# A change to a kernel

A Trainium2 kernel in raw Bass. Each change is traced through the code before it is run; then its result is given, and at the end why.

## The inputs

From the reference program:

~~~python
kernel_name = 'mk_xattn_seq_d1_seqx_r4_1e631f'
~~~

The reference program's inputs, by name, type and shape:

~~~text
x: float32 [32, 256, 256]
ctx_768: float32 [32, 256, 192]
L0_xattn_ln1_g: float32 [256]
L0_xattn_ln1_b: float32 [256]
L0_xattn_ln2_g: float32 [256]
L0_xattn_ln2_b: float32 [256]
L0_xattn_ln3_g: float32 [256]
L0_xattn_ln3_b: float32 [256]
L0_xattn_sa_wq: float32 [256, 1024]
L0_xattn_sa_wk: float32 [256, 1024]
L0_xattn_sa_wv: float32 [256, 1024]
L0_xattn_sa_wo: float32 [1024, 256]
L0_xattn_sa_bo: float32 [256]
L0_xattn_ca_wq: float32 [256, 1024]
L0_xattn_ca_wk: float32 [192, 1024]
L0_xattn_ca_wv: float32 [192, 1024]
L0_xattn_ca_wo: float32 [1024, 256]
L0_xattn_ca_bo: float32 [256]
L0_xattn_ff_w1: float32 [256, 2048]
L0_xattn_ff_b1: float32 [2048]
L0_xattn_ff_w2: float32 [1024, 256]
L0_xattn_ff_b2: float32 [256]
~~~

## The kernel

This version passes the check below. Parts that the changes do not touch are left out, as marked.

~~~python
from contextlib import ExitStack
from concourse import mybir
F32 = mybir.dt.float32
F32R = mybir.dt.float32r
ALU = mybir.AluOpType
ACT = mybir.ActivationFunctionType
AX_X = mybir.AxisListType.X
P = 128
D = 256
DK = D // P
S = 256
IT = S // P
H = 16
DH = 64
# ... lines 15 to 20 stand in the diff
NB = P // BLK
ROWS = 2 * IT
BANKS = 3
MOVES = 16 * NB * NB
STAGES = 4
EPS = 1e-5
SCALE = DH ** -0.5
DFF = 4 * D
FT = DFF // P
WCOLS = 2048
FILL, START, STEADY, LAST, DRAIN = ("nxt",), ("cur", "nxt"), ("prv", "cur", "nxt"), ("prv", "cur"), ("prv",)
LEFT, RIGHT = slice(0, DH), slice(DH, 2 * DH)
STEP_UNITS = (
# ... lines 34 to 38 left out
ORDER = [user for step in STEP_UNITS for user in step]
# ... lines 40 to 42 left out
def user_before(t, unit, batches):
    place = [u for u, _ in ORDER].index(unit)
    if not isinstance(t, int):
        place -= BANKS
        u, part = ORDER[place]
        return u, batch_of(t - 1 if place < 0 else t, part)
    while t >= -1:
# ... lines 50 to 52 left out
        u, part = ORDER[place]
# ... lines 54 to 56 left out
def attended(t, n, parts):
    part, step = ("prv", n + 2) if n < 2 else ("cur", n - 2)
    return (batch_of(t, part), step) if part in parts else None
def attended_before(t, n, parts):
    if n:
        return attended(t, n - 1, parts)
    return (t - 1, 1) if "prv" in parts else None
def moved(t, n, parts):
    if n:
        return (t, n - 1) if "cur" in parts else None
    return (t - 1, STEPS - 1) if "prv" in parts else None
def two_steps_before(b, n):
    return (b, n - 2) if n >= 2 else (b - 1, n + 2)
def batch_of(t, part):
    return t - 1 if part == "prv" else t if part == "cur" else t + 1
def at_least(eng, sem, value):
# ... lines 73 to 79 stand in the diff
            iteration(t + i if i else t, STEADY, (1 + i) % 2)
    for t in (batches - 3, batches - 2):
        iteration(t, STEADY, t % 2)
    iteration(batches - 1, LAST, 1)
    iteration(batches, DRAIN, 0)
PIECES = (("qk", 0), ("v", 0), ("qk", 2), ("qk", 4), ("v", 1), ("qk", 6), ("wo", 0), ("wo", 1))
# ... lines 86 to 97 left out
def block_kernel(nc, x, ctx, ln1_g, ln1_b, ln2_g, ln2_b, ln3_g, ln3_b, sa_wq, sa_wk, sa_wv, sa_wo, sa_bo,
                 ca_wq, ca_wk, ca_wv, ca_wo, ca_bo, ff_w1, ff_b1, ff_w2, ff_b2, out):
    B = x.shape[0]
    DC = ca_wk.shape[0]
    stack = ExitStack()
    with stack:
# ... lines 104 to 107 left out
        def sem(name):
            return stack.enter_context(nc.semaphore(name))
        x_sa = nc.dram_tensor("x_sa_dram", (B, S, D), F32).ap()
        x_ca = nc.dram_tensor("x_ca_dram", (B, S, D), F32).ap()
        rows_t = nc.dram_tensor("rows_t_dram", (D, S), F32).ap()
        s_ps = psum("s_ps", [P, 2, 2, IT * S])
        unit_ps = psum("unit_ps", [P, BANKS, 2 * S])
        o_ps = psum("o_ps", [P, 2, S])
        w_hi = sb("w_hi", [P, 4, WCOLS], F32R)
        w_lo = sb("w_lo", [P, 4, WCOLS], F32R)
        w_stage = sb("w_stage", [P, STAGES, WCOLS])
        ln_gain = sb("ln_gain", [P, 3, DK])
        ln_bias = sb("ln_bias", [P, 3, DK])
        b1_col = sb("b1_col", [P, 2 * FT])
        out_bias = sb("out_bias", [P, 3, D])
        ident = sb("ident", [P, P])
# ... lines 124 to 126 left out
        x_n = sb("x_n", [P, IT, D])
        ctx_in = sb("ctx_in", [P, DK, S])
        x_res = sb("x_res", [P, IT, D])
# ... lines 130 to 138 left out
        hT = sb("hT", [P, DK, S])
        hT_hi = sb("hT_hi", [P, 2, DK, S], F32R)
# ... lines 141 to 150 left out
        hid = probs[:, 0, 0:2, :]
        a_hi = sb("a_hi", [P, PAIRS, S], F32R)
        a_lo = sb("a_lo", [P, PAIRS, S], F32R)
        gate = probs[:, 1, 0:2, :]
        row_blocks = blocks[:, 0, 0, 0:2, :].rearrange("p a (e r) -> p (a e) r", r=IT * BLK)
        rows_in = pT[:, 0, 0, 0:DK, :]
        PARAMS = 16 * 8
        const_ready = sem("const_ready")
        ident_zero = sem("ident_zero")
        norm_ld = sem("norm_ld")
        param_ld = sem("param_ld")
        piece_ld = [sem(f"piece_ld{i}") for i in range(len(PIECES))]
        ca_ld = sem("ca_ld")
        ff_ld = [sem(f"ff_ld{i}") for i in range(3)]
        w_hi_done = sem("w_hi_done")
# ... lines 166 to 171 stand in the diff
                self.res_ld = sem(f"{name}_res_ld")
                self.stored = sem(f"{name}_stored")
                self.bn_done = sem(f"{name}_bn_done")
                self.stats_done = sem(f"{name}_stats_done")
                self.eps_done = sem(f"{name}_eps_done")
                self.rstd_ready = sem(f"{name}_rstd_ready")
                self.ln_done = sem(f"{name}_ln_done")
                self.x_full = sem(f"{name}_x_full")
# ... lines 180 to 182 left out
                self.x_hi = sem(f"{name}_x_hi")
                self.x_lo = sem(f"{name}_x_lo")
                self.xrb_done = sem(f"{name}_xrb_done")
# ... lines 186 to 241 left out
        ca = Pass("ca", 1, x_sa, x_ca, True, (ca_wq, ca_wk, ca_wv, ca_wo), B, 4)
        at = Attention("at")
        ff = FeedForwardPass("ff", 2, x_ca)
        SCALES = (SCALE, 1.0, 1.0, 1.0)
        TOTAL = 2 * B
        def pass_of(b, home):
            return home if not isinstance(b, int) else sa if b < B else ca
        def over_attention(eng, iteration):
# ... lines 250 to 275 left out
        def lo_first(t, n):
            return placed(t, n, {(-1, 1): [0], (-1, 3): [1, 2], (0, 0): [3], (0, 1): [4]}, {})
        def lo_last(t, n):
            return placed(t, n, {(0, 1): [5], (0, 2): [6], (0, 3): [7]},
                          {(-1, 1): [0], (-1, 2): [1, 2], (-1, 3): [3], (0, 0): [4], (0, 1): [5], (0, 3): [6], (1, 1): [7]})
        def by_blocks(t, parts):
# ... lines 282 to 289 stand in the diff
            return (at, pass_of(t + 1, home), t + 1) if "nxt" in parts else None
        def tiles(a):
            return a.rearrange("(i p) d -> p i d", p=P)
        def f32(a):
            return a.bitcast(F32)
# ... lines 295 to 299 left out
        def _(sp):
            def load_piece(i):
                for slot in columns(PIECES[i])[0]:
# ... lines 303 to 308 left out
                    else:
                        sp.dma_start(columns_of(w_stage, PIECES[i], slot), w[:, :, cols]).then_inc(piece_ld[i], 16)
            def load_cross_weight(slot):
                w = ca.weights[slot]
                sp.wait_ge(w_lo_done, len(PIECES))
                if w.shape[0] == DC:
                    last = slice(DA, 2 * DA)
# ... lines 316 to 329 left out
            def load_rows(b, rows):
                normalised, stored = in_register(b), in_register(16 * (b + B + 1))
                sp.wait_ge(ff.ln_done, normalised)
                sp.wait_ge(at.stored, stored)
                sp.dma_start(x_ln[:], rows).then_inc(ff.x_ld, 16)
# ... lines 335 to 339 left out
            def load_rows_transposed(b):
                stored, shifted = in_register(16 * NB * (b - 1)), in_register(b)
# ... lines 342 to 347 left out
            def move_blocks(b, n, home):
# ... lines 349 to 357 left out
            def attention_iteration(t, parts, home):
                if "nxt" in parts and (ph := pass_of(t + 1, home)).has_ctx:
                    load_context(ph, t + 1)
                for n in range(STEPS):
                    if n == 3 and "prv" in parts:
                        ph = pass_of(t - 1, home)
                        sp.wait_ge(at.wo_done, 2 * t)
                        sp.dma_start(tiles(ph.x_to[t - 1 - ph.first]), x_out[:]).then_inc(at.stored, 16)
                    if "cur" in parts:
                        ph = pass_of(t, home)
                        move_blocks(t, n, home)
                        if n == 1:
                            at_least(sp, at.xrb_done, t)
                            sp.dma_start(x_res[:], tiles(ph.x_in[t - ph.first])).then_inc(at.res_ld, 16)
                    if isinstance(t, int) and t == 1:
# ... lines 373 to 378 stand in the diff
                load_piece(i)
            load_norm(sp, 1, ln2_g, ln2_b, param_ld)
            load_norm(sp, 2, ln3_g, ln3_b, param_ld)
            sp.dma_start(b1_col[:], ff_b1.rearrange("(k p) -> p k", p=P),
                         allow_slow_non_contiguous=True).then_inc(param_ld, 16)
            for i, b in enumerate((sa_bo, ca_bo, ff_b2)):
# ... lines 385 to 403 stand in the diff
            sp.wait_ge(ff.stored, 16 * B)
        @block.tensor
        def _(pe):
            def three(a_hi, a_lo, b_hi, b_lo):
                return [(a_hi, b_hi), (a_hi, b_lo), (a_lo, b_hi)]
            def product(dst, terms, start=True, stop=True):
                for n, (a, b) in enumerate(terms):
                    last = nc.tensor.matmul(dst, a, b, start=start and n == 0, stop=stop and n == len(terms) - 1)
                return last
            def scores(t, m):
# ... lines 414 to 418 left out
                for it in range(IT):
                    rows = slice(it * P, (it + 1) * P)
                    for n, (q, k) in enumerate(((qk_hi, qk_hi), (qk_hi, qk_lo), (qk_lo, qk_hi))):
                        for hd, part in enumerate((LEFT, RIGHT)):
                            last = nc.tensor.matmul(s_ps[:, m % 2, hd, it * S:(it + 1) * S], q[part, r, 0, rows],
                                                    k[part, r, 1, :], start=n == 0, stop=n == 2)
                last.then_inc(at.s_full, 1)
            def attend(b, n, home):
# ... lines 427 to 429 left out
                for i in range(2):
                    p = pT[:, n % 2, i, :, :].rearrange("p a (j h i c) -> p j h i a c", j=IT, h=2, i=IT)
                    for jt in range(IT):
                        for hd, part in enumerate((LEFT, RIGHT)):
                            last = nc.tensor.matmul(o_ps[part, i, :], v_f[:, jt, 2 * (2 * n + i) + hd, :], p[:, jt, hd],
# ... lines 435 to 445 left out
            def run_unit(t, home, unit, part):
# ... lines 447 to 462 left out
                elif unit[0] == "v":
# ... lines 464 to 468 left out
                    product(bank, [(h, w) for w, h in projection(2, cols, ph.kv, rows)]).then_inc(at.v_full, 1)
                elif unit[0] == "wo":
                    half = unit[1]
                    if first:
                        pe.wait_ge(w_lo_done, ph.pieces_before + PIECES.index(("wo", half)) + 1)
                    pe.wait_ge(at.a_lo_done, b * STEPS + 2 * half + 2)
                    for it in range(IT):
                        rows = slice(it * P, (it + 1) * P)
                        last = product(bank[:, it * D:(it + 1) * D],
                                       [term for m in range(half * HALF, (half + 1) * HALF)
                                        for term in three(a_hi[:, m, rows], a_lo[:, m, rows], w_hi[:, 3, m * D:(m + 1) * D],
                                                          w_lo[:, 3, m * D:(m + 1) * D])])
                    last.then_inc(at.wo_full, 1)
                else:
                    pe.wait_ge(at.ln_done, b + 1)
                    for k in range(DK):
                        for it in range(IT):
# ... lines 486 to 503 stand in the diff
                    pe.wait_ge(ff.x_lo, t + 1)
                at_least(pe, ff.hid_done, g - 3)
                for half in range(2):
                    cols = slice(half * DFF + m * P, half * DFF + (m + 1) * P)
                    last = product(s_ps[:, m % 4 // 2, m % 2, half * S:(half + 1) * S],
                                   [term for k in range(DK) for term in three(w_hi[:, k, cols], w_lo[:, k, cols],
                                                                              hT_hi[:, parity, k, :], hT_lo[:, parity, k, :])])
                last.then_inc(ff.p_full, 1)
            def down(b, m):
                pe.wait_ge(ff.u_lo, b * FT + m + 1)
                if m == 0:
                    at_least(pe, ff.y_done, IT * b)
                for it, bank in enumerate((unit_ps[:, 0, :], unit_ps[:, 1, :])):
                    rows = slice(it * P, (it + 1) * P)
                    last = product(bank[:, 0:D], three(a_hi[:, m, rows], a_lo[:, m, rows],
                                                       w_hi[:, 2, m * D:(m + 1) * D], w_lo[:, 2, m * D:(m + 1) * D]),
# ... lines 520 to 547 stand in the diff
            def split_piece(p):
                i = p % len(PIECES)
                act.wait_ge(piece_ld[i], 16 * len(columns(PIECES[i])[0]))
                if p >= len(PIECES):
                    act.wait_ge(ca_ld, 16 * 8)
                    kind, j = PIECES[i]
                    if kind == "qk":
                        act.wait_ge(at.qk_full, (B - 1) * PAIRS + j + 2)
                    elif kind == "v":
                        act.wait_ge(at.v_full, 4 * (B - 1) + 2 * j + 2)
# ... lines 558 to 563 left out
            def split_ff_weight(k):
                act.wait_ge(ff_ld[k], 16)
                nc.scalar.activation(w_hi[:, k, :], w_stage[:, k, :], ACT.Copy).then_inc(ff_hi_done, 1)
            def load_rows(sems, ph, b):
                at_least(act, sems.ln_done, b)
                if sems is ff:
                    act.wait_ge(at.ln_done, TOTAL)
                    act.wait_ge(at.stored, 16 * (B + 1))
                elif ph is ca:
                    act.wait_ge(at.stored, 16 * (b - B + 1))
                act.dma_start(x_ln[:], tiles(ph.x_in[0 if sems is ff else b - ph.first])).then_inc(sems.x_ld, 16)
            def normalise(sems, b):
                act.wait_ge(sems.x_ld, 16 * (b + 1))
                act.wait_ge(sems.rstd_ready, b + 1)
                at_least(act, sems.x_full, b)
                for it in range(IT):
                    op = nc.scalar.activation(x_n[:, it, :], x_ln[:, it, :], ACT.Identity, bias=ln_shift[:, it:it + 1],
                                              scale=rstd[:, it:it + 1])
                op.then_inc(sems.ln_done, 1)
# ... lines 583 to 590 left out
            def attended_hi(b, n):
                act.wait_ge(at.o_full, b * STEPS + n + 1)
                if n % 2 == 0:
                    at_least(act, at.wo_full, 2 * b - 2 + n // 2 + 1)
                nc.scalar.copy(a_hi[:, 2 * n:2 * n + 2, :], o_ps[:]).then_inc(at.a_hi_done, 1)
            def move_blocks(b, n, home):
                act.wait_ge(at.blocks_done, b * PAIRS + 2 * n + 2)
                at_least(act, at.o_full, b * STEPS + n - 1)
                for i in range(pass_of(b, home).by_act):
                    j = NB - 1
                    act.dma_start(pT[j * BLK:(j + 1) * BLK, n % 2, :, i, :],
                                  blocks[i * BLK:(i + 1) * BLK, n % 2, :, j, :]).then_inc(landed(b, n, home)[0], 16)
            def split_inputs(b, home):
                ph = pass_of(b, home)
                at_least(act, at.v_full, 4 * b)
                if ph.has_ctx:
                    act.wait_ge(at.ctx_ld, 16 * (b - ph.first + 1))
                    at_least(act, at.ctx_lo, 2 * (b - ph.first))
                    nc.scalar.copy(hT_hi[:, 1, :, :], ctx_in[:]).then_inc(at.ctx_hi, 1)
                act.wait_ge(at.h_done, b + 1)
                nc.scalar.copy(hT_hi[:, 0, :, :], hT[:]).then_inc(at.x_hi, 1)
            def evacuated_early(n):
                return [unit for unit in STEP_UNITS[n] if unit[0][0] in ("qk", "v")][:2 if n % 2 == 0 else 1]
            def split_unit(t, unit, part):
                b = batch_of(t, part)
                bank = unit_ps[:, bank_of(unit), :]
                if unit[0] == "qk":
                    act.wait_ge(at.qk_full, b * PAIRS + unit[1] + 1)
                    nc.scalar.copy(qk_hi[:, unit[1] % RING, :, :],
                                   bank.rearrange("p (a s) -> p a s", a=2)).then_inc(at.qk_hi, 1)
                elif unit[0] == "v":
                    _, c, jt = unit
                    act.wait_ge(at.v_full, 4 * b + 2 * c + jt + 1)
# ... lines 624 to 630 stand in the diff
                for n in range(STEPS):
                    units = [unit for unit in STEP_UNITS[n] if unit[1] in parts]
                    if behind := attended_before(t, n, parts):
                        attended_hi(*behind)
# ... lines 635 to 648 left out
                    if n == 1 and norm:
                        normalise(norm[0], norm[2])
                    if n == 2 and "nxt" in parts and parts != FILL:
                        split_inputs(t + 1, home)
                    if ready := moved(t, n, parts):
# ... lines 654 to 686 stand in the diff
            def split_piece(p):
                i = p % len(PIECES)
                dve.wait_ge(w_hi_done, p + 1)
                for slot in columns(PIECES[i])[0]:
                    op = nc.vector.scalar_tensor_tensor(columns_of(w_lo, PIECES[i], slot), columns_of(w_stage, PIECES[i], slot),
                                                        SCALES[slot], f32(columns_of(w_hi, PIECES[i], slot)), ALU.mult, ALU.subtract)
                op.then_inc(w_lo_done, 1)
            def split_ff_weight(k):
                dve.wait_ge(ff_hi_done, k + 1)
                nc.vector.tensor_tensor(w_lo[:, k, :], w_stage[:, k, :], f32(w_hi[:, k, :]), ALU.subtract).then_inc(ff_lo_done, 1)
            def norm_statistics(ph, b):
                dve.wait_ge(ph.x_ld, 16 * (b + 1))
                for it in range(IT):
                    op = nc.vector.bn_stats(bn[:, it, :], x_ln[:, it, :])
                op.then_inc(ph.bn_done, 1)
            def norm_moments(ph):
                for it in range(IT):
                    op = nc.vector.bn_aggr(mean_var[:, it, :], bn[:, it, :])
                op.then_inc(ph.stats_done, 1)
            def normalise(ph, b):
                dve.wait_ge(ph.stats_done, b + 1)
                dve.wait_ge(ph.rstd_ready, b + 1)
                for it in range(IT):
                    op = nc.vector.tensor_scalar(x_n[:, it, :], x_ln[:, it, :], mean_var[:, it, 0:1], rstd[:, it:it + 1],
                                                 ALU.subtract, ALU.mult)
                op.then_inc(ph.ln_done, 1)
            def scale_shift(ph, k, src):
                return nc.vector.tensor_scalar(hT[:, k, :], src, ln_gain[:, ph.norm, k:k + 1], ln_bias[:, ph.norm, k:k + 1],
                                               ALU.mult, ALU.add)
            def maxima(t, m):
                dve.wait_ge(at.s_full, t * PAIRS + m + 1)
                nc.vector.tensor_reduce(neg_max[:, m % RING, :], s_ps[:, m % 2, :, :].rearrange("p h (i j) -> p (h i) j", j=S),
                                        AX_X, ALU.max, negate=True).then_inc(at.max_done, 1)
            def invert_sums(t, m):
                dve.wait_ge(at.exp_done, t * PAIRS + m + 1)
                nc.vector.reciprocal(row_inv[:, m % RING, :], row_sum[:, m % RING, :]).then_inc(at.inv_done, 1)
# ... lines 723 to 731 left out
            def attended_lo(b, n):
                dve.wait_ge(at.a_hi_done, b * STEPS + n + 1)
                nc.vector.tensor_tensor(a_lo[:, 2 * n:2 * n + 2, :], o_ps[:], f32(a_hi[:, 2 * n:2 * n + 2, :]),
                                        ALU.subtract).then_inc(at.a_lo_done, 1)
            def qk_remainders(b, m):
                dve.wait_ge(at.qk_hi, b * PAIRS + m + 1)
                nc.vector.tensor_tensor(qk_lo[:, m % RING, :, :],
                                        unit_ps[:, bank_of(("qk", m)), :].rearrange("p (a s) -> p a s", a=2),
                                        f32(qk_hi[:, m % RING, :, :]), ALU.subtract).then_inc(at.qk_lo, 1)
            def scale_inputs(b, home):
                dve.wait_ge(at.x_full, b + 1)
                at_least(dve, at.x_lo, b)
                for k in range(DK):
                    op = scale_shift(pass_of(b, home), k, unit_ps[:, bank_of(("x",)), k * S:(k + 1) * S])
                op.then_inc(at.h_done, 1)
            def x_remainder(b):
                dve.wait_ge(at.x_hi, b + 1)
                nc.vector.tensor_tensor(hT_lo[:, 0, :, :], hT[:], f32(hT_hi[:, 0, :, :]), ALU.subtract).then_inc(at.x_lo, 1)
            def context_remainder(b):
                dve.wait_ge(at.ctx_hi, b - ca.first + 1)
                nc.vector.tensor_tensor(hT_lo[:, 1, 0, :], ctx_in[:, 0, :], f32(hT_hi[:, 1, 0, :]), ALU.subtract).then_inc(at.ctx_lo, 1)
            def project_out(b, half):
                dve.wait_ge(at.wo_full, 2 * b + half + 1)
                if half == 0:
                    dve.wait_ge(at.xrb_done, b + 1)
                    at_least(dve, at.stored, 16 * b)
                else:
                    dve.wait_ge(at.wo_done, 2 * b + 1)
# ... lines 760 to 818 stand in the diff
                at_least(dve, ff.u_lo, g - 1)
                nc.vector.scalar_tensor_tensor(hid[:, m % 2, :], s_ps[:, m % 4 // 2, m % 2, 0:S], b1_col[:, m:m + 1],
                                               gate[:, m % 2, :], ALU.add, ALU.mult).then_inc(ff.hid_done, 1)
            def transpose_rows(b):
                dve.wait_ge(ff.ln_done, b + 1)
                nc.vector.transpose(row_blocks.rearrange("p e (i r) -> p i e r", i=IT),
                                    x_n[:].rearrange("p i (e c) -> p i e c", c=BLK)).then_inc(ff.row_blocks, 1)
            def scale_rows(b):
                dve.wait_ge(ff.rows_ld, 16 * (b - 1))
                for k in range(DK):
                    op = nc.vector.tensor_scalar(hT[:, k, :].rearrange("p (q r i) -> p q i r", q=NB, i=IT),
                                                 rows_in[:, k, :].rearrange("p (q i r) -> p q i r", q=NB, i=IT),
                                                 ln_gain[:, 2, k:k + 1], ln_bias[:, 2, k:k + 1], ALU.mult, ALU.add)
                op.then_inc(ff.h_done, 1)
# ... lines 833 to 876 stand in the diff
            nc.gpsimd.memset(neg_half[:], -0.5).then_inc(const_ready, 1)
            nc.gpsimd.memset(eps[:], EPS).then_inc(const_ready, 1)
            nc.gpsimd.memset(zero[:], 0.0).then_inc(const_ready, 1)
            nc.gpsimd.memset(ident[:], 0.0).then_inc(ident_zero, 1)
            pool.wait_ge(ident_zero, 1)
            nc.gpsimd.affine_select(out=ident[:], in_=ident[:], compare_op=ALU.not_equal, fill=1.0, base=0,
                                    pattern=[[-1, P]], channel_multiplier=1).then_inc(const_ready, 1)
            pool.wait_ge(const_ready, 4)
            def deviation(ph, b):
                pool.wait_ge(ph.stats_done, b + 1)
                nc.gpsimd.tensor_tensor(var_eps[:], mean_var[:, :, 1], eps[:], ALU.add).then_inc(ph.eps_done, 1)
                nc.gpsimd.tensor_tensor(neg_mean[:], zero[:], mean_var[:, :, 0], ALU.subtract).then_inc(ph.eps_done, 1)
# ... lines 889 to 892 left out
            def residual(ph, b, bias):
                pool.wait_ge(ph.res_ld, 16 * (b + 1))
                if ph is not ff:
                    at_least(pool, ph.wo_done, 2 * b - 1)
                nc.gpsimd.tensor_tensor(x_rb[:], x_res[:], out_bias[:, bias:bias + 1, :].broadcast_to([P, IT, D]),
                                        ALU.add).then_inc(ph.xrb_done, 1)
            def normalise(t, m):
                pool.wait_ge(at.inv_done, t * PAIRS + m + 1)
                nc.gpsimd.tensor_tensor(probs[:, m % 2, :, :], probs[:, m % 2, :, :],
                                        row_inv[:, m % RING, :].unsqueeze(2).broadcast_to([P, ROWS, S]),
                                        ALU.mult).then_inc(at.norm_done, 1)
            def context_remainders(b):
                c = b - ca.first
                pool.wait_ge(at.norm_done, (b - 1) * PAIRS + 6)
                pool.wait_ge(at.ctx_hi, c + 1)
# ... lines 908 to 914 stand in the diff
                for n in range(STEPS):
                    if "prv" in parts and n == 1:
                        residual(at, t - 1, pass_of(t - 1, home).norm)
                    if n == 1 and norm:
                        deviation(norm[0], norm[2])
                    if "cur" in parts:
                        normalise(t, 2 * n)
                        normalise(t, 2 * n + 1)
# ... lines 923 to 938 stand in the diff
            over_batches(pool, B, iteration)
_INS = ["x", "ctx_768"] + ["L0_xattn_" + n for n in (
    "ln1_g ln1_b ln2_g ln2_b ln3_g ln3_b sa_wq sa_wk sa_wv sa_wo sa_bo ca_wq ca_wk ca_wv ca_wo ca_bo "
    "ff_w1 ff_b1 ff_w2 ff_b2").split()]
# ... lines 943 to 962 left out
~~~

## The check

Each version is built for the chip and then run in the instruction-level simulator with its race detector on. The run must end, and the outputs must be finite and agree with the reference within bounds. A version can fail by a data race, a semaphore race, a deadlock, NaN or inf, wrong values, a read of memory that it has not written, or a refusal by the build. The simulator fills memory that was never written with NaN and refuses most reads of bytes that still belong to an earlier tile. The race detector takes semaphore waits and drains, with what follows from them, as order. Queue order serves between TensorE's matmuls and transposes, except in the row-tile case below; on another engine it does not order a compute instruction's write after an earlier compute instruction's read, whatever the distance. It also counts as data races, when nothing orders them, two engines on one PSUM bank and 32-partition quadrant, reads included; two matmuls from different row tiles of one tiling mode into one bank and quadrant; and two Pool instructions in which different Q7 cores both read or both write the same 16 partitions, the cores being counted from each operand's start partition. A wait on an engine's compute instruction covers its earlier compute instructions. Most reads of SBUF or PSUM bytes last written under another tensor's name are refused, padding included.

## Change 1, to the kernel above

~~~diff
--- before.py
+++ after.py
@@ -15,6 +15,7 @@
 DA = H * DH
 PAIRS = H // 2
 HALF = PAIRS // 2
+BEGUN = 4
 STEPS = PAIRS // 2
 RING = 4
 BLK = 32
@@ -73,7 +74,6 @@
     if not (isinstance(value, int) and value <= 0):
         eng.wait_ge(sem, value)
 def over_batches(eng, batches, iteration):
-    iteration(-1, FILL, 1)
     iteration(0, START, 0)
     with eng.Fori(1, batches - 4, 2) as t:
         for i in range(2):
@@ -166,6 +166,7 @@
         w_lo_done = sem("w_lo_done")
         ff_hi_done = sem("ff_hi_done")
         ff_lo_done = sem("ff_lo_done")
+        ff_w2_lo = sem("ff_w2_lo")
         class NormSemaphores:
             def __init__(self, name):
                 self.x_ld = sem(f"{name}_x_ld")
@@ -282,8 +283,6 @@
             return parts in (STEADY,) and "nxt" in parts
         def rows_ahead(t, parts):
             return parts in (START, STEADY) and not (isinstance(t, int) and t + 2 >= B)
-        def ff_splits(parts, n):
-            return [n] if parts == DRAIN and n < 3 else []
         def next_norm(t, parts, home):
             if parts == LAST:
                 return ff, ff, 0
@@ -373,6 +372,11 @@
                         load_cross_weight(n)
                     for k in {(B + 1, 2): [0], (B + 1, 3): [1], (TOTAL - 1, 0): [2]}.get((t, n), []) if isinstance(t, int) else []:
                         load_ff_weight(k)
+                    if parts == LAST and n == 2:
+                        load_rows(1, tiles(x_ca[1]))
+                    if parts == DRAIN and n == 0:
+                        sp.wait_ge(at.xrb_done, TOTAL)
+                        sp.dma_start(x_res[:], tiles(x_ca[0])).then_inc(ff.res_ld, 16)
             sp.dma_start(x_ln[:], tiles(x[0])).then_inc(at.x_ld, 16)
             load_piece(0)
             for i in range(1, len(PIECES)):
@@ -385,19 +389,17 @@
                 sp.dma_start(out_bias[:, i, :], b.unsqueeze(0).broadcast_to([P, D])).then_inc(param_ld, 16)
             over_attention(sp, attention_iteration)
             def iteration(t, parts, _parity):
-                if parts == START:
-                    load_rows(1, tiles(x_ca[1]))
                 if by_blocks(t, parts):
                     store_row_blocks(t + 1)
                 if "prv" in parts:
                     sp.wait_ge(ff.y_done, IT * t)
                     sp.dma_start(tiles(out[t - 1]), x_out[:]).then_inc(ff.stored, 16)
-                    sp.wait_ge(ff.stored, 16 * t)
-                if "cur" in parts:
-                    at_least(sp, ff.xrb_done, t)
-                    sp.dma_start(x_res[:], tiles(x_ca[t])).then_inc(ff.res_ld, 16)
                 if by_blocks(t, parts):
                     load_rows_transposed(t + 1)
+                if "cur" in parts and parts != START:
+                    sp.wait_ge(ff.stored, 16 * t)
+                    sp.wait_ge(ff.xrb_done, t)
+                    sp.dma_start(x_res[:], tiles(x_ca[t])).then_inc(ff.res_ld, 16)
                 if rows_ahead(t, parts):
                     load_rows(t + 2, x_ca[t + 2].rearrange("(p i) d -> p i d", i=IT))
             over_batches(sp, B, iteration)
@@ -486,18 +488,6 @@
                             last = nc.tensor.transpose(bank[:, k * S + it * P:k * S + (it + 1) * P],
                                                        x_n[:, it, k * P:(k + 1) * P], ident[:])
                     last.then_inc(at.x_full, 1)
-            def attention_iteration(t, parts, home):
-                for n in range(STEPS):
-                    if "cur" in parts:
-                        scores(t, 2 * n)
-                        scores(t, 2 * n + 1)
-                    for unit, part in STEP_UNITS[n]:
-                        if part in parts:
-                            run_unit(t, home, unit, part)
-                    if behind := attended(t, n, parts):
-                        attend(*behind, home)
-            pe.wait_ge(const_ready, 4)
-            over_attention(pe, attention_iteration)
             def hidden(t, m, parity):
                 g = t * FT + m
                 if m == 0:
@@ -520,28 +510,55 @@
                                    start=m == 0, stop=m == FT - 1)
                     if m == FT - 1:
                         last.then_inc(ff.w2_full, 1)
+            def transpose_rows(b):
+                pe.wait_ge(ff.ln_done, b + 1)
+                for k in range(DK):
+                    for it in range(IT):
+                        last = nc.tensor.transpose(unit_ps[:, 2, k * S + it * P:k * S + (it + 1) * P],
+                                                   x_n[:, it, k * P:(k + 1) * P], ident[:])
+                last.then_inc(ff.x_full, 1)
+            def end_attention():
+                last = TOTAL - 1
+                pe.wait_ge(at.wo_done, 2 * last)
+                transpose_rows(0)
+                run_unit(TOTAL, ca, ("wo", 0), "prv")
+                attend(last, 2, ca)
+                pe.wait_ge(ff_lo_done, 2)
+                pe.wait_ge(at.exp_done, TOTAL * PAIRS)
+                for m in range(BEGUN - 1):
+                    hidden(0, m, 0)
+                attend(last, 3, ca)
+                hidden(0, BEGUN - 1, 0)
+                run_unit(TOTAL, ca, ("wo", 1), "prv")
+            def attention_iteration(t, parts, home):
+                if parts == DRAIN:
+                    end_attention()
+                    return
+                for n in range(STEPS):
+                    if "cur" in parts:
+                        scores(t, 2 * n)
+                        scores(t, 2 * n + 1)
+                    for unit, part in STEP_UNITS[n]:
+                        if part in parts:
+                            run_unit(t, home, unit, part)
+                    if behind := attended(t, n, parts):
+                        attend(*behind, home)
+            pe.wait_ge(const_ready, 4)
+            over_attention(pe, attention_iteration)
             def iteration(t, parts, parity):
-                if parts == FILL:
-                    pe.wait_ge(at.wo_done, 2 * TOTAL)
-                if parts == START:
-                    pe.wait_ge(ff_lo_done, 2)
                 for m in range(FT):
-                    if "cur" in parts:
+                    if "cur" in parts and not (parts == START and m < BEGUN):
                         hidden(t, m, parity)
-                    if m == FT - 4 and parts in (FILL, START):
-                        pe.wait_ge(ff.ln_done, t + 2)
-                        at_least(pe, ff.h_done, t + 1)
-                        for k in range(DK):
-                            for it in range(IT):
-                                last = nc.tensor.transpose(unit_ps[:, 2, k * S + it * P:k * S + (it + 1) * P],
-                                                           x_n[:, it, k * P:(k + 1) * P], ident[:])
-                        last.then_inc(ff.x_full, 1)
+                    if m == BEGUN + 1 and parts == START:
+                        transpose_rows(1)
                     if m < 2 and "prv" in parts:
                         down(t - 1, m + FT - 2)
-                    if m == 2 and parts == START:
-                        pe.wait_ge(ff_lo_done, 3)
-                    if m >= 2 and "cur" in parts:
-                        down(t, m - 2)
+                    if m == BEGUN and parts == START:
+                        pe.wait_ge(at.wo_done, 2 * TOTAL - 1)
+                        pe.wait_ge(ff_w2_lo, 1)
+                    if "cur" in parts:
+                        for d in {4: (0,), 5: (1,), 6: (2, 3), 7: (4, 5)}.get(m, ()) if parts == START else (m - 2,) if m >= 2 else ():
+                            down(t, d)
             over_batches(pe, B, iteration)
         @block.scalar
         def _(act):
@@ -624,7 +641,38 @@
                     at_least(act, at.o_full, b * STEPS - 2 + 2 * c)
                     nc.scalar.copy(v_f[:, jt, c * PAIRS:(c + 1) * PAIRS, :],
                                    bank.rearrange("p (h d) -> p h d", d=DH)).then_inc(at.v_done, 1)
+            def gelu(t, m):
+                g = t * FT + m
+                act.wait_ge(ff.p_full, g + 1)
+                at_least(act, ff.hid_done, g - 1)
+                nc.scalar.activation(gate[:, m % 2, :], s_ps[:, m % 4 // 2, m % 2, S:2 * S], ACT.Gelu,
+                                     bias=b1_col[:, FT + m:FT + m + 1]).then_inc(ff.gate_done, 1)
+            def hidden_hi(t, m):
+                act.wait_ge(ff.hid_done, t * FT + m + 1)
+                nc.scalar.copy(a_hi[:, m, :], hid[:, m % 2, :]).then_inc(ff.u_hi, 1)
+            def rows_hi(b, side):
+                act.wait_ge(ff.h_done, b + 1)
+                nc.scalar.copy(hT_hi[:, side, :, :], hT[:]).then_inc(ff.x_hi, 1)
+            def end_attention():
+                last = TOTAL - 1
+                attended_hi(last, 1)
+                act.wait_ge(at.qk_full, TOTAL * PAIRS)
+                split_ff_weight(0)
+                move_blocks(last, 3, ca)
+                split_ff_weight(1)
+                act.wait_ge(at.v_full, 4 * TOTAL)
+                rows_hi(0, 0)
+                split_ff_weight(2)
+                attended_hi(last, 2)
+                act.wait_ge(param_ld, PARAMS)
+                gelu(0, 0)
+                gelu(0, 1)
+                hidden_hi(0, 0)
+                attended_hi(last, 3)
             def attention_iteration(t, parts, home):
+                if parts == DRAIN:
+                    end_attention()
+                    return
                 norm = next_norm(t, parts, home)
                 if norm and parts != FILL:
                     load_rows(*norm)
@@ -654,33 +702,18 @@
                         move_blocks(*ready, home)
                     for p in hi_last(t, n):
                         split_piece(p)
-                    for k in ff_splits(parts, n):
-                        if n == 0:
-                            act.wait_ge(at.v_full, 4 * TOTAL)
-                        split_ff_weight(k)
             load_norm(act, 0, ln1_g, ln1_b, norm_ld)
             over_attention(act, attention_iteration)
-            act.wait_ge(param_ld, PARAMS)
-            def gelu(t, m):
-                g = t * FT + m
-                act.wait_ge(ff.p_full, g + 1)
-                at_least(act, ff.hid_done, g - 1)
-                nc.scalar.activation(gate[:, m % 2, :], s_ps[:, m % 4 // 2, m % 2, S:2 * S], ACT.Gelu,
-                                     bias=b1_col[:, FT + m:FT + m + 1]).then_inc(ff.gate_done, 1)
-            def hidden_hi(t, m):
-                act.wait_ge(ff.hid_done, t * FT + m + 1)
-                nc.scalar.copy(a_hi[:, m, :], hid[:, m % 2, :]).then_inc(ff.u_hi, 1)
             def iteration(t, parts, parity):
                 for m in range(FT):
-                    if "cur" in parts:
+                    if "cur" in parts and not (parts == START and m < 2):
                         gelu(t, m)
                         if m:
                             hidden_hi(t, m - 1)
                         if m == FT - 1:
                             hidden_hi(t, m)
-                    if "nxt" in parts and m == (FT - 2 if by_blocks(t, parts) else FT - 3):
-                        act.wait_ge(ff.h_done, t + 2)
-                        nc.scalar.copy(hT_hi[:, 1 - parity, :, :], hT[:]).then_inc(ff.x_hi, 1)
+                    if "nxt" in parts and m == (FT - 2 if parts == START else FT - 3):
+                        rows_hi(t + 1, 1 - parity)
             over_batches(act, B, iteration)
         @block.vector
         def _(dve):
@@ -760,59 +793,6 @@
                 other = x_out if half else x_rb
                 nc.vector.tensor_tensor(x_out[:], unit_ps[:, bank_of(("wo", half)), :].rearrange("p (i d) -> p i d", d=D),
                                         other[:], ALU.add).then_inc(at.wo_done, 1)
-            def attention_iteration(t, parts, home):
-                norm = next_norm(t, parts, home)
-                if isinstance(t, int) and t == 1:
-                    dve.wait_ge(param_ld, PARAMS)
-                for n in range(STEPS):
-                    pairs = [(batch_of(t, part), unit[1]) for unit, part in STEP_UNITS[n] if unit[0] == "qk" and part in parts]
-                    if n == 1 and norm:
-                        dve.wait_ge(norm[0].bn_done, norm[2] + 1)
-                    if "cur" in parts:
-                        maxima(t, 2 * n)
-                    if behind := moved(t, n, parts):
-                        transpose_blocks(behind[0], 2 * behind[1] + 1, home)
-                    if "cur" in parts:
-                        maxima(t, 2 * n + 1)
-                    if n == 1 and norm:
-                        norm_moments(norm[0])
-                    if n == 3 and parts == FILL:
-                        x_remainder(t + 1)
-                    if n != 1 or parts == FILL:
-                        for p in lo_first(t, n):
-                            split_piece(p)
-                    if "cur" in parts:
-                        invert_sums(t, 2 * n)
-                    if n == 2 and "nxt" in parts:
-                        if parts == FILL:
-                            dve.wait_ge(norm_ld, 16 * 2)
-                        scale_inputs(t + 1, home)
-                    for pair in pairs[:1]:
-                        qk_remainders(*pair)
-                    if behind := attended_before(t, n, parts):
-                        attended_lo(*behind)
-                    if n == 0 and norm:
-                        norm_statistics(norm[0], norm[2])
-                    if "cur" in parts:
-                        invert_sums(t, 2 * n + 1)
-                    for pair in pairs[1:]:
-                        qk_remainders(*pair)
-                    if n == 1 and parts != FILL:
-                        for p in lo_first(t, n):
-                            split_piece(p)
-                    if "cur" in parts:
-                        transpose_blocks(t, 2 * n, home)
-                    if n == 2 and "nxt" in parts and parts != FILL:
-                        x_remainder(t + 1)
-                        if pass_of(t + 1, home).has_ctx:
-                            context_remainder(t + 1)
-                    if n % 2 and "prv" in parts:
-                        project_out(t - 1, n // 2)
-                    for p in lo_last(t, n):
-                        split_piece(p)
-                    for k in ff_splits(parts, n):
-                        split_ff_weight(k)
-            over_attention(dve, attention_iteration)
             def gated(t, m):
                 g = t * FT + m
                 dve.wait_ge(ff.gate_done, g + 1)
@@ -833,44 +813,113 @@
             def rows_lo(b, side):
                 dve.wait_ge(ff.x_hi, b + 1)
                 nc.vector.tensor_tensor(hT_lo[:, side, :, :], hT[:], f32(hT_hi[:, side, :, :]), ALU.subtract).then_inc(ff.x_lo, 1)
+            def scale_transposed(b):
+                dve.wait_ge(ff.x_full, b + 1)
+                for k in range(DK):
+                    op = scale_shift(ff, k, unit_ps[:, 2, k * S:(k + 1) * S])
+                op.then_inc(ff.h_done, 1)
+            def end_attention():
+                last = TOTAL - 1
+                transpose_blocks(last, PAIRS - 1, ca)
+                attended_lo(last, 1)
+                split_ff_weight(0)
+                scale_transposed(0)
+                split_ff_weight(1)
+                rows_lo(0, 0)
+                project_out(last, 0)
+                attended_lo(last, 2)
+                norm_statistics(ff, 1)
+                gated(0, 0)
+                dve.wait_ge(ff.bn_done, 2)
+                norm_moments(ff)
+                gated(0, 1)
+                attended_lo(last, 3)
+                gated(0, 2)
+                dve.wait_ge(ff.x_full, 1)
+                normalise(ff, 1)
+                gated(0, 3)
+                project_out(last, 1)
+            def attention_iteration(t, parts, home):
+                if parts == DRAIN:
+                    end_attention()
+                    return
+                norm = next_norm(t, parts, home)
+                if isinstance(t, int) and t == 1:
+                    dve.wait_ge(param_ld, PARAMS)
+                for n in range(STEPS):
+                    pairs = [(batch_of(t, part), unit[1]) for unit, part in STEP_UNITS[n] if unit[0] == "qk" and part in parts]
+                    if n == 1 and norm:
+                        dve.wait_ge(norm[0].bn_done, norm[2] + 1)
+                    if "cur" in parts:
+                        maxima(t, 2 * n)
+                    if behind := moved(t, n, parts):
+                        transpose_blocks(behind[0], 2 * behind[1] + 1, home)
+                    if "cur" in parts:
+                        maxima(t, 2 * n + 1)
+                    if n == 1 and norm:
+                        norm_moments(norm[0])
+                    if n == 3 and parts == FILL:
+                        x_remainder(t + 1)
+                    if n != 1 or parts == FILL:
+                        for p in lo_first(t, n):
+                            split_piece(p)
+                    if "cur" in parts:
+                        invert_sums(t, 2 * n)
+                    if n == 2 and "nxt" in parts:
+                        if parts == FILL:
+                            dve.wait_ge(norm_ld, 16 * 2)
+                        scale_inputs(t + 1, home)
+                    for pair in pairs[:1]:
+                        qk_remainders(*pair)
+                    if behind := attended_before(t, n, parts):
+                        attended_lo(*behind)
+                    if n == 0 and norm:
+                        norm_statistics(norm[0], norm[2])
+                    if "cur" in parts:
+                        invert_sums(t, 2 * n + 1)
+                    for pair in pairs[1:]:
+                        qk_remainders(*pair)
+                    if n == 1 and parts != FILL:
+                        for p in lo_first(t, n):
+                            split_piece(p)
+                    if "cur" in parts:
+                        transpose_blocks(t, 2 * n, home)
+                    if n == 2 and "nxt" in parts and parts != FILL:
+                        x_remainder(t + 1)
+                        if pass_of(t + 1, home).has_ctx:
+                            context_remainder(t + 1)
+                    if n % 2 and "prv" in parts:
+                        project_out(t - 1, n // 2)
+                    for p in lo_last(t, n):
+                        split_piece(p)
+            over_attention(dve, attention_iteration)
             def iteration(t, parts, parity):
                 for m in range(FT):
-                    if m == 1 and parts == START:
-                        dve.wait_ge(ff.bn_done, t + 2)
                     if m == FT - 1 and rows_ahead(t, parts):
                         dve.wait_ge(ff.bn_done, t + 3)
-                    if m == FT - 1 and by_blocks(t, parts):
+                    if (m == FT - 2 and by_blocks(t, parts)) or (m == FT - 1 and parts == START):
                         rows_lo(t + 1, 1 - parity)
-                    if "cur" in parts:
+                    if "cur" in parts and not (parts == START and m < BEGUN):
                         gated(t, m)
-                    if m == 0 and parts == START:
-                        norm_statistics(ff, 1)
                     if m == 0 and by_blocks(t, parts):
                         dve.wait_ge(ff.x_full, 2)
                         normalise(ff, t + 1)
                         transpose_rows(t + 1)
-                    if m == 1 and parts == START:
-                        norm_moments(ff)
                     if m == 1 and "prv" in parts:
                         dve.wait_ge(ff.xrb_done, t)
                         for it, bank in enumerate((unit_ps[:, 0, :], unit_ps[:, 1, :])):
                             dve.wait_ge(ff.w2_full, IT * (t - 1) + it + 1)
                             nc.vector.tensor_tensor(x_out[:, it, :], bank[:, 0:D], x_rb[:, it, :], ALU.add).then_inc(ff.y_done, 1)
-                    if m == 3 and parts == START:
-                        normalise(ff, 1)
-                    if m == FT - 4 and parts in (FILL, START):
-                        dve.wait_ge(ff.x_full, t + 2)
-                        for k in range(DK):
-                            op = scale_shift(ff, k, unit_ps[:, 2, k * S:(k + 1) * S])
-                        op.then_inc(ff.h_done, 1)
-                    if m == FT - 3 and by_blocks(t, parts):
+                    if m == BEGUN + 1 and parts == START:
+                        scale_transposed(1)
+                    if m == FT - 4 and by_blocks(t, parts):
                         scale_rows(t + 1)
-                    if m == FT - 2 and parts in (FILL, START):
-                        rows_lo(t + 1, 1 - parity)
                     if m == FT - 2 and rows_ahead(t, parts):
                         norm_statistics(ff, t + 2)
                     if m == FT - 1 and rows_ahead(t, parts):
                         norm_moments(ff)
+                if parts == START:
+                    dve.wait_ge(at.stored, 16 * TOTAL)
             over_batches(dve, B, iteration)
         @block.gpsimd
         def _(pool):
@@ -908,7 +957,17 @@
                 nc.gpsimd.tensor_tensor(hT_hi[RIGHT, 1, 1, :], ctx_in[RIGHT, 1, :], f32(hT_hi[RIGHT, 1, 1, :]),
                                         ALU.subtract).then_inc(at.ctx_lo, 1)
                 pool.wait_ge(at.ctx_lo, 2 * c + 2)
+            def hidden_lo(t, m):
+                pool.wait_ge(ff.u_hi, t * FT + m + 1)
+                nc.gpsimd.tensor_tensor(a_lo[:, m, :], hid[:, m % 2, :], f32(a_hi[:, m, :]), ALU.subtract).then_inc(ff.u_lo, 1)
+            def end_attention():
+                residual(at, TOTAL - 1, ca.norm)
+                pool.wait_ge(ff_hi_done, 3)
+                nc.gpsimd.tensor_tensor(w_lo[:, 2, :], w_stage[:, 2, :], f32(w_hi[:, 2, :]), ALU.subtract).then_inc(ff_w2_lo, 1)
             def attention_iteration(t, parts, home):
+                if parts == DRAIN:
+                    end_attention()
+                    return
                 norm = next_norm(t, parts, home)
                 if isinstance(t, int) and t == 1:
                     pool.wait_ge(param_ld, PARAMS)
@@ -923,16 +982,13 @@
                     if n == 2 and "nxt" in parts and pass_of(t + 1, home).has_ctx:
                         context_remainders(t + 1)
             over_attention(pool, attention_iteration)
-            def hidden_lo(t, m):
-                pool.wait_ge(ff.u_hi, t * FT + m + 1)
-                nc.gpsimd.tensor_tensor(a_lo[:, m, :], hid[:, m % 2, :], f32(a_hi[:, m, :]), ALU.subtract).then_inc(ff.u_lo, 1)
             def iteration(t, parts, parity):
                 for m in range(FT):
                     if "cur" in parts:
                         hidden_lo(t, m)
                     if m == 5 and "cur" in parts:
                         residual(ff, t, 2)
-                    if m == 1 and parts == START:
+                    if m == 0 and parts == START:
                         deviation(ff, 1)
                     if m == FT - 1 and rows_ahead(t, parts):
                         deviation(ff, t + 2)
~~~

### Trace

1. The hunks in the diff's order.
- `BEGUN = 4` is added, and `iteration(-1, FILL, 1)` leaves `over_batches`.
- A semaphore `ff_w2_lo` is added, and `ff_splits` is removed.
- SP: the loads of `x_ln` for batch 1 and of `x_res` for batch 0 move into LAST and DRAIN. The feed-forward `x_res` load moves after `load_rows_transposed`.
- PE: `transpose_rows` (bank 2 of `unit_ps`) and `end_attention` are added. `hidden(0, 0..3)` go before `("wo", 1)`. The wait on `at.wo_done` becomes `2 * TOTAL - 1`, and the downs of START are regrouped.
- ACT: `end_attention` and `rows_hi` are added, and gelu 0 and 1 move.
- DVE: `scale_transposed` and `end_attention` are added. `gated(0, 0..3)` go before `project_out(last, 1)`, and a final wait on `at.stored` is added.
- Pool: the third `w_lo` slice is computed here, and `hidden_lo` moves up.

2. Can the new drain deadlock? PE starts with `pe.wait_ge(at.wo_done, 2 * last)`, which batch last-1 gives in LAST at n=3, and then waits `ff.ln_done` 1, which ACT gives in LAST. `("wo", 0)` needs `a_lo_done` at `last * 4 + 2`, which DVE's second call `attended_lo(last, 1)` gives. `hidden(0, 0)` needs `ff_lo_done` 2 and `x_lo` 1. DVE issues both before `project_out(last, 0)`. `attended_hi(last, 2)` follows `attend(last, 2)`, which PE issues before `hidden`. `gated(0, 0)` needs `gelu(0, 0)`, which needs only `p_full` 1. `attended_hi(last, 3)` on ACT follows `hidden_hi(0, 0)`, which needs `hid_done` 1. No cycle shows among the printed waits.

3. Do `hidden(0, 0..3)` overwrite scores in `s_ps` that are still in use? `pe.wait_ge(at.exp_done, TOTAL * PAIRS)` covers the last exponentials, and each of those needs its maxima first. The four banks are free.

4. Does `hidden_hi(0, 0)` overwrite `a_hi[:, 0, :]` while `("wo", 0)` reads it? It waits `hid_done` 1, which follows `gate_done` 1, which follows `p_full` 1. PE increments `p_full` after the `("wo", 0)` matmuls, and a wait on an engine's instruction covers the earlier ones. Heads 4 to 7, read by `("wo", 1)`, are written only after `p_full` 5, which PE issues later. Pool's `a_lo` writes follow by `u_hi`.

5. Is `w_lo[:, 2, :]` still in use when Pool writes it? `pool.wait_ge(ff_hi_done, 3)` follows ACT's `act.wait_ge(at.v_full, 4 * TOTAL)`, so the value weights have been read. `w_lo[:, 3]` is untouched. PE reads the slice only in `down`, after `pe.wait_ge(ff_w2_lo, 1)`. Pool operands here are all SBUF, so they are legal.

6. Is `transpose_rows(0)` in bank 2 read before the bank's next use? `scale_transposed(0)` on DVE waits `x_full` 1. `hidden(0, 0)` on PE waits `ff.x_lo` 1, whose `rows_lo(0, 0)` follows `h_done` and `x_hi`. So a `("wo", 1)` in bank 2 comes after the read. What last held bank 2 in LAST, and the waits inside `run_unit`, are in lines left out.

7. Removed wait: FILL had `pe.wait_ge(at.wo_done, 2 * TOTAL)`, before any feed-forward write to `unit_ps`. What now orders those writes after the last read of `("wo", 1)`? `project_out(b, half)` adds 1 to `wo_done` per half: with b = TOTAL-1, half 0 brings it to 2·TOTAL-1 and half 1 to 2·TOTAL. The new line `pe.wait_ge(at.wo_done, 2 * TOTAL - 1)` thus covers half 0 only, so the read `unit_ps[:, bank_of(("wo", half)), :]` of half 1 is not covered by it.

8. PE by hand in START after `run_unit(TOTAL, ca, ("wo", 1), "prv")`:
- m=4: `hidden(0, 4)` waits `hid_done` ≥ 1. Then `wo_done` ≥ 2·TOTAL-1 and `ff_w2_lo` ≥ 1. Then `down(0, 0)` waits `u_lo` ≥ 1, while `at_least(pe, ff.y_done, 0)` emits nothing. It writes banks 0 and 1.
- m=5: `hidden(0, 5)` waits `hid_done` ≥ 2. Then `transpose_rows(1)` waits `ff.ln_done` ≥ 2 and writes bank 2.

9. DVE by hand: `gated(0, 0)`, `norm_moments`, `gated(0, 1)`, `attended_lo(last, 3)`, `gated(0, 2)`, `normalise(ff, 1)`, `gated(0, 3)`, `project_out(last, 1)`. `hid_done` reaches 2 at the second `gated`, and `ln_done` reaches 2 at `normalise(ff, 1)`. Both come before `project_out(last, 1)`, and a wait covers earlier instructions, not later ones.

10. Could another chain cover it? `u_lo` 1 follows `hidden_lo(0, 0)`, then `u_hi` 1, then `hid_done` 1: all earlier. `ff_w2_lo` follows `residual(at, last)` and `ff_hi_done` 3; that residual waits only `wo_done` ≥ 2·last-1. None leads from `project_out(last, 1)`.

11. Does the bank of `("wo", 1)` matter, its `bank_of` line being left out? `BANKS = 3` leaves three cases. In bank 0 or 1, `down(0, 0)` overwrites it at m=4. In bank 2, `transpose_rows(1)` overwrites it at m=5. In each, a PE write is unordered with a DVE read of the same bank and all four quadrants. The first wait that could imply the read is `hidden_lo` of m=4 or later, through `gated(0, 4)`; `down(0, 4)` at m=7 is too late. The Trainium skill's PSUM page says such accesses are not arbitrated and must be guarded by semaphore per bank and quadrant.

12. Remaining places: `x_n` is overwritten by `normalise(ff, 1)` only after `dve.wait_ge(ff.x_full, 1)`, and `x_out` only after `dve.wait_ge(at.stored, 16 * TOTAL)`. `x_res` is reloaded after `xrb_done` TOTAL. The residual of batch 0 writes `x_rb` after Pool's m=5 `hidden_lo`, which follows `gated(0, 5)` and so the last projections. All these close.

13. Weighing: the drain seems free of cycles and the operands are legal. The lost order between `project_out(last, 1)` and PE's next write to its bank holds for every possible bank, so the race detector should report it whatever the timing. Wrong values could come only behind it. The forecast is a data race on a `unit_ps` bank.

Verdict before the run: it fails with a data race (chance of passing: 8 in 100).

### Result

The version failed with a data race.

~~~text
PsumBankConflict: PSUM bank conflict (core 0): PE WRITE(unit_ps) and the earlier DVE READ(unit_ps) both use PSUM bank 6, partitions 0-31, and nothing orders them: the earlier instruction is DVE instruction #2955 and engine PE is only synchronized with DVE instructions through #2953.
Prior Instruction I-7202 : DVE TensorTensor wait:S[at_wo_done]>=127 out=[dt.float32@x_out_set:[[512, 128], [1, 512]]] in=[dt.float32@unit_ps_set+1024:[[1536, 128], [1, 512]], dt.float32@x_out_set:[[512, 128], [1, 512]]] op=AluOpType.add  update:S[at_wo_done]++1
Current Instruction I-3761 :  PE Matmult wait:S[ff_ln_done]>=2 out=[dt.float32@unit_ps_set+1024:[[1536, 128], [1, 128]]] in=[dt.float32@ident_set:[[128, 128], [1, 128]], dt.float32@x_n_set:[[512, 128], [1, 128]]] start_tensor_calc=True stop_tensor_calc=True is_transpose=True tile_size=(128, 128) tile_position=(0, 0) 
~~~

## Trying a fix

Step 7 found it; step 11's bank 2 case applies. DVE #2955 is `project_out(last, 1)`, its wait 127 being `2 * b + 1`; PE's `2 * TOTAL - 1` is also 127. Offset 1024 is bank 2, written by `transpose_rows(1)`. PE needs count 128, before either possible overwrite.

~~~diff
--- before.py
+++ after.py
@@ -555,5 +555,5 @@
                         down(t - 1, m + FT - 2)
                     if m == BEGUN and parts == START:
-                        pe.wait_ge(at.wo_done, 2 * TOTAL - 1)
+                        pe.wait_ge(at.wo_done, 2 * TOTAL)
                         pe.wait_ge(ff_w2_lo, 1)
                     if "cur" in parts:
~~~

At m=4 PE now waits for the second `project_out(last, 1)` increment, ahead of `down(0, 0)` and `transpose_rows(1)`. No cycle shows: `("wo", 1)` and hidden 0 to 3 are already issued, and DVE's `gated(0, 3)` needs only `u_lo` 2, which ACT and Pool supply without later PE work. The hidden work begun early stays. The remaining risk is another race in the regrouped START, or a wait in left-out lines, that the first message hid. Chance of passing: 88 in 100.

The patched version passed the check.

The patched version passes in the simulator, with no race, deadlock or wrong value left there; it was not run on a chip. It cures the fault but adds more order than needed: `hidden(0, 5)` and `down(0, 0)` now also wait for half 1, though only bank 2 needs that. `down(0, 0)` writes banks 0 and 1, so the one overwrite to hold back was `transpose_rows(1)`, not "either possible overwrite". `gated(0, 3)` does not need "only `u_lo` 2": `dve.wait_ge(ff.gate_done, g + 1)` asks for 4 too. No other printed place needs mending.

## Why change 1 failed

The rule is stated by the check and by the Trainium skill's PSUM page: two engines' accesses to one PSUM bank and quadrant must be ordered.

Before the change, `pe.wait_ge(at.wo_done, 2 * TOTAL)` in FILL stood ahead of every feed-forward write to `unit_ps`. It went with the FILL iteration. A chip would be exposed too: the page says such accesses are not arbitrated, and an early transpose would overwrite the unread product (not run).

The trace in hindsight. The forecast of a data race was right. Steps 7 to 10 decided it. Step 11 left the bank open, as `bank_of` is not printed; the message settles slot 2, so `transpose_rows(1)` at m = 5 is the first writer.

Step 4 is false as worded: "Heads 4 to 7, read by `("wo", 1)`, are written only after `p_full` 5". Those are head pairs 4 to 7 of 8, and `attended_hi(last, 2)` and `attended_hi(last, 3)` write them earlier; only the overwrites, by `hidden_hi(0, 4)` to `hidden_hi(0, 7)`, follow `p_full` 5, so the step's conclusion stands.

Step 10 is false in "waits only `wo_done` ≥ 2·last-1": `residual` also waits `ph.res_ld`. The finding stands.

Steps 3 and 6 partly rest on left-out lines. The pass of the patched version settles that the drain does not deadlock.

To carry over. When a change moves work ahead of a removed semaphore wait, recount which increment each remaining wait covers, and test every PSUM bank written afterwards against the last read that the old, larger count had covered.
